# A change to a kernel

A Trainium2 kernel in raw Bass. Each change is traced through the code before it is run; then its result is given, and at the end why.

## The inputs

The reference program's inputs, by name, type and shape:

~~~text
L0_attn_x: float32 [2, 1024, 512]
L0_attn_Wq: float32 [512, 512]
L0_attn_bq: float32 [512]
L0_attn_Wk: float32 [512, 16]
L0_attn_bk: float32 [16]
L0_attn_Wv: float32 [512, 16]
L0_attn_bv: float32 [16]
L0_attn_Wo: float32 [512, 512]
L0_attn_bo: float32 [512]
L0_ffn_w_gate_up: float32 [2752, 512]
L0_ffn_w_down: float32 [512, 1376]
L1_attn_Wq: float32 [512, 512]
L1_attn_Wk: float32 [512, 128]
L1_attn_Wv: float32 [512, 128]
L1_attn_Wo: float32 [512, 512]
L1_ffn_W_base: float32 [512, 512]
L1_ffn_b_base: float32 [512]
L1_ffn_W_router: float32 [8, 512]
L1_ffn_lora_A: float32 [8, 16, 512]
L1_ffn_lora_B: float32 [8, 512, 16]
~~~

## The kernel

This version passes the check below. Parts that the changes do not touch are left out, as marked.

~~~python
from contextlib import ExitStack
import concourse.bass as bass
from concourse import mybir
ALU = mybir.AluOpType
ACT = mybir.ActivationFunctionType
BF16 = mybir.dt.bfloat16
F32 = mybir.dt.float32
F32R = mybir.dt.float32r
U32 = mybir.dt.uint32
AX_X = mybir.AxisListType.X
P = 128
B, N, D = 2, 1024, 512
T = B * N
TT = T // P
KC = D // P
CH = 512
NCH = T // CH
# ... lines 18 to 22 left out
TPC = CH // P
# ... lines 24 to 38 left out
HI_LAG = 2
# ... lines 40 to 44 left out
HALF = P // 2
XN_RING = [4, TT]
NX = TPC * HG
MAX_END = [1.0, 0.95]
LAST_MAX_END = [0.42, 0.0]
AHEAD = [6, NX]
FIRST_PROJ = [7, 2]
STEPS_PER_QUAD = 3
# ... lines 53 to 62 stand in the diff
    kts = TPC * (qc + 1) if causal else KT
    heads = (0, 2, 1, 3) if n == GROUPS - 1 and not causal else range(HG)
    return [(kt, h, max(0, kt - TPC * qc) * P if causal else 0) for kt in range(kts) for h in heads]
def weight_views(t, j):
    w = width_f(j)
    gu = KC * 2 * P
    return (t[:, 0:gu].rearrange("p (q c) -> p q c", c=P)[:, :, 0:w], t[0:w, gu:gu + D])
def row0(h):
# ... lines 71 to 81 left out
        before = [(n - 1, 1, None, None)] if n else []
# ... lines 83 to 86 left out
            for i, norm in enumerate(NORMS):
                first = first + r[0][2 + step * i:2 + step * (i + 1)] + [norm]
            first = first + r[0][2 + step * len(NORMS):]
        blocks.append(first[:2] + before + first[2:] + r[1][:2] + [(n, 0, None, None)] + r[1][2:])
    blocks[-1].append((B * NG - 1, 1, None, None))
    return blocks
def maxima_in_product(i, k, count):
    j = 4 * (i - FIRST_MAX_AT) + k - 1
# ... lines 95 to 102 stand in the diff
    w = max_width(causal, c, qt)
    return P if w == P else 2 * P if w == 2 * P else CH if w <= CH else 2 * CH
def masked_by_vector(causal, c):
    return causal and c > 0
def norms_through(causal):
    items = [item for block in max_blocks(causal) for item in block]
    return items.index(NORMS[-1]) + 1
def tail_ring():
# ... lines 111 to 113 left out
def build(nc, x, wq0, bq0, wk0, bk0, wv0, bv0, wo0, bo0, wgu, wdn, wq1, wk1, wv1, wo1,
          wbase, bbase, wrt, la, lb, rcos, rsin, out):
    ctx = ExitStack()
    with ctx:
        def sb(name, shape, dt=F32):
            return ctx.enter_context(nc.sbuf_tensor(name, shape, dt))
        def sem(name):
            return ctx.enter_context(nc.semaphore(name))
# ... lines 122 to 124 left out
        acc = sb("acc", [P, TT, D])
        xnT = sb("xnT", [P, KC, T])
# ... lines 127 to 139 left out
        stats = sb("stats", [P, TT, 6])
# ... lines 141 to 145 left out
        with ExitStack() as own:
# ... lines 147 to 154 left out
            x_hi = fb("x_hi", [P, 2, KC, CH], F32R)
            x_lo = fb("x_lo", [P, 2, KC, CH], F32R)
# ... lines 157 to 159 left out
        NQ = KC + 1
# ... lines 161 to 212 left out
        q32 = [region(CH) for _ in range(NQ)]
# ... lines 214 to 242 left out
        assert used[0] <= AR - 2 * KC * D
        ps = ctx.enter_context(nc.psum_tensor("ps", [P, 8 * CH], F32))
        def bank(i, n=1):
            return ps[:, i * CH:(i + n) * CH]
        def sems(l):
            names = (
                     "eps_done sqrt_done xn_ready xn_T xnT_ready acc_biased q_ready q32_ready rope_done hi_done rest_ready mid_done "
                     "lo_done p_masked v_ready v_done v_slot_ready s_ready p_ready pv_done o_copied x_ready "
# ... lines 251 to 257 stand in the diff
            S["q_out"] = [sem(f"q_out{m}_{l}") for m in range(NQ)]
            S["slot_in"] = [sem(f"slot_in{u}_{l}") for u in range(SLOTS)]
            S["m_in"] = [sem(f"m_in{c}_{l}") for c in range(QC)]
            S["o_out"] = [sem(f"o_out{c}_{l}") for c in range(QC)]
            S["raw_in"] = [sem(f"raw_in{i}_{l}") for i in range(2 - 2 * l)]
            S["stored"] = [sem(f"stored{i}_{l}") for i in range(8 * l)]
            S["wo_in"] = sem(f"wo_in_{l}")
            S["wf_in"] = sem(f"wf_in_{l}")
            S["wr_in"] = sem(f"wr_in_{l}")
# ... lines 267 to 272 stand in the diff
        swap = [i ^ 1 for i in range(32)]
        const_a = sem("const_a")
        const_b = sem("const_b")
        iota_done = sem("iota_done")
        sel_made = sem("sel_made")
        dve_chain = sem("dve_chain")
        KVW = [DH, NG * DH]
        V_STEPS = [NCH, TT]
        per_group = [sum(len(main_items(l == 1, c)) for c in range(QC)) for l in (0, 1)]
        group_quads = [n // HG for n in per_group]
# ... lines 283 to 288 stand in the diff
            def load_output_weight(l):
                sp.dma_start(w_o[:, :, :], (wo0, wo1)[l].rearrange("(k p) n -> p k n", p=P)).then_inc(L[l]["wo_in"], 16)
            def load_projections(l):
                S = L[l]
                wq, wk, wv = ((wq0, wk0, wv0), (wq1, wk1, wv1))[l]
                kw = KVW[l]
                r = "(k p) n -> p k n"
                sp.dma_start(w_q[:, :, :], wq.rearrange(r, p=P)).then_inc(S["wp_in"], 16)
# ... lines 297 to 304 left out
            def load_ffn0(js):
                S = L[0]
                for j in js:
# ... lines 308 to 310 left out
                    if j >= 2:
                        sp.wait_ge(S["w_ready"], j - 1)
                    for g in range(2):
                        sp.dma_start(gu[:, :, g, 0:w], wgu[:, g * F + j * P:g * F + j * P + w].rearrange("(k p) n -> p k n", p=P)).then_inc(S["raw_in"][j % 2], 16)
                    sp.dma_start(raw[0:w, GU:GU + D], wdn[j * P:j * P + w, :]).then_inc(S["raw_in"][j % 2], 16)
            def load_ffn1():
                S = L[1]
                r = "(k p) n -> p k n"
                sp.dma_start(w_ar[:, :, 0:E * R], la.rearrange(r, p=P)).then_inc(S["wr_in"], 16)
                sp.dma_start(w_ar[:, :, E * R:E * R + E], wrt.rearrange(r, p=P)).then_inc(S["wr_in"], 16)
                sp.dma_start(w_base, wbase.rearrange(r, p=P)).then_inc(S["wf_in"], 16)
# ... lines 322 to 328 stand in the diff
                    p = part1[m][:, s, :] if l else part0[m][:, s, :].bitcast(F32)
                    rows = slice(s * DH, (s + 1) * DH)
                    cols = slice(cc * CH, (cc + 1) * CH)
                    if m < KC:
                        h0 = b * H + m * (P // DH)
                        dst, src = qparts[l][h0:h0 + P // DH, rows, cols], p
                    elif l == 0:
                        dst, src = kparts[l][b:b + 1, rows, cols], p[0:DH, :]
# ... lines 337 to 380 left out
            def store_o(l, n, c):
# ... lines 382 to 384 left out
                for h in range(HG):
                    head = n % NG * HG + h
                    r = head % (P // DH) * DH
                    sp.dma_start(xnT[r:r + DH, head // (P // DH), b * N + c * CH:b * N + (c + 1) * CH],
# ... lines 389 to 391 left out
            def attention(l):
# ... lines 393 to 411 left out
                for n in range(GROUPS):
# ... lines 413 to 420 left out
                    store_o(l, n, 1)
                    if l == 0 and n == 2:
                        sp.wait_ge(S["q_ready"], NCH * NQ)
                        load_projections(1)
                    if l == 0 and n == GROUPS - 4:
                        sp.wait_ge(S["wo_ready"], 1)
                        load_output_weight(1)
# ... lines 428 to 434 stand in the diff
            load_projections(0)
            load_ffn0(range(W_SLOTS + 2, FT))
            for l in (0, 1):
                S = L[l]
                if l == 1:
                    sp.wait_ge(L[0]["y2_ready"], TT)
                    load_ffn1()
# ... lines 442 to 451 left out
        def _(pool):
# ... lines 453 to 471 left out
            for l in (0, 1):
                S = L[l]
                pool.wait_ge(S["lo_done"], NQ)
# ... lines 475 to 487 left out
                def low(c):
                    pool.wait_ge(S["xo_hi_done"], KC * (c + 1))
                    pool.tensor_tensor(xo_lo[:, c % 2, :, :], xnT[:, :, c * CH:(c + 1) * CH], xo_hi[:, c % 2, :, :].bitcast(F32),
                                       ALU.subtract).then_inc(S["xo_ready"], 1)
                at = 0
                for n in range(GROUPS):
                    for c in range(QC):
                        if c == 1 and 1 <= n <= TT // 2:
# ... lines 496 to 498 left out
                            for t in (2 * n - 2, 2 * n - 1):
                                pool.tensor_tensor(acc[:, t, :], acc[:, t, :], bias_o[:, :], ALU.add).then_inc(S["acc_biased"], 1)
                        if (n, c) == (GROUPS - 5, 0):
                            pool.wait_ge(S["wo_hi_done"], KC)
                            pool.tensor_tensor(wo_lo[:, :, :], w_o[:, :, :], wo_hi[:, :, :].bitcast(F32), ALU.subtract).then_inc(S["wo_ready"], 1)
# ... lines 504 to 522 left out
        def _(act):
            for l in (0, 1):
# ... lines 525 to 528 left out
                def copy_T(g):
                    for t in range(g * TPC, (g + 1) * TPC):
                        act.wait_ge(S["xn_T"], t + 1)
                        src = bank(T_BANKS[t % 4] if l else 4 + t % 4)
                        act.activation(xnT[:, :, t * P:(t + 1) * P], src.rearrange("p (k q) -> p k q", k=KC), ACT.Copy).then_inc(S["xnT_ready"], 1)
                def copy_hl(g):
                    for t in range(g * TPC, (g + 1) * TPC):
                        act.wait_ge(S["hl_ready"], t + 1)
                        act.activation(hl[:, t, :], bank(3 + t % 4)[:, 0:E * R + E], ACT.Copy).then_inc(S["hl_sb"], 1)
# ... lines 538 to 541 left out
                    copy_T(1)
                    copy_T(2)
                    deviation(1, 3)
                    copy_hl(0)
                    copy_T(3)
                    for g in range(1, NCH):
                        copy_hl(g)
                if l == 0:
# ... lines 550 to 555 stand in the diff
                        if r and n < W_SLOTS - 1:
                            act.wait_ge(S["slot_free"], (W_SLOTS - 1) * NCH * (r - 1) + (W_SLOTS - 1) * (NCH - 1) + n + 1)
                        elif r:
                            act.wait_ge(S["y_ready"], TT * r)
                        for raw, hi in zip(weight_views(w_raw[:, j % 2, :], j), weight_views(w_hi[:, n, :], j)):
                            act.activation(hi, raw, ACT.Copy).then_inc(S["whi_done"], 1)
                    def gate(r, c, n):
                        j = ROUNDS[r][n]
                        w = width_f(j)
                        act.wait_ge(S["gu_ready"], NCH * W_SLOTS * r + c * len(ROUNDS[r]) + n + 1)
                        act.activation(sil[0:w, n % 2, :], bank(n % 2)[0:w, :], ACT.Silu).then_inc(S["silu_done"], 1)
# ... lines 567 to 573 stand in the diff
                    for r, js in enumerate(ROUNDS):
                        for c in range(NCH):
                            after = c == NCH - 1 and r < len(ROUNDS) - 1
                            gate(r, c, 0)
                            if r == 0 and c < NCH - 1:
                                copy_T(c + 1)
                            x_high(c + 1)
                            gate(r, c, 1)
# ... lines 582 to 585 left out
                            if len(js) > 2:
                                gate(r, c, 2)
                            if after:
                                for j in ROUNDS[r + 1][1:]:
                                    w_high(j)
                else:
                    act.wait_ge(S["gap_done"], 1)
                    act.activation(egap, gap, ACT.Exp).then_inc(S["egap_done"], 1)
# ... lines 594 to 600 stand in the diff
                    dst = part1[m][0:rows, 0, :] if l else part0[m][0:rows, 0, :]
# ... lines 602 to 614 stand in the diff
                    src = bank(i % 3)
                    if l == 0:
                        rows = 2 * DH if m == KC else P
                        bias = bias_q[:, m:m + 1] if m < KC else bias_kv[:, 0:1]
                        high(i, src, bias if m < KC else bias_kv[0:DH, 0:1])
                        act.activation(q32[m][0:rows, :], src[0:rows, :], ACT.Identity, bias=bias).then_inc(S["q32_ready"], 1)
                    else:
                        act.activation(q32[m], src, ACT.Copy).then_inc(S["q32_ready"], 1)
                def split(i):
                    if HI_LAG <= i < NCH * NQ + HI_LAG:
                        high_roped(i - HI_LAG)
                    if i > HI_LAG:
                        middle(i - HI_LAG - 1)
                def copy_hwT(t):
                    act.wait_ge(S["hwT_ready"], t + 1)
                    act.activation(hwT[:, t % HWT_RING, :], bank(7)[:, 0:P], ACT.Copy).then_inc(S["hwT_sb"], 1)
                def copy_v(t):
                    b, kt = divmod(t, KT)
                    act.wait_ge(S["v_ready"], t + 1)
                    src = bank(7)[:, 0:KVW[1]].rearrange("p (h d) -> p h d", h=NG)
                    act.activation(v_all[:, b * NG:(b + 1) * NG, kt, 0:DH], src, ACT.Copy).then_inc(S["v_done"], 1)
                if l == 0:
                    for i in range(NCH * NQ):
                        whole(i)
                else:
                    for i in range(NQ):
                        whole(i)
                    copy_hwT(0)
                    copied = NQ
                    for t in range(TT):
# ... lines 645 to 660 stand in the diff
                act.sem_inc(S["p_ready"], SP_RING)
                def xo_high(c, k):
                    if c < QC:
                        act.wait_ge(S["x_done"], norms_through(l == 1))
                    else:
                        act.wait_ge(S["on_ready"], (c - QC) * KC + k + 1)
                        act.wait_ge(S["y2_ready"], (c - 1) * TPC)
                    act.activation(xo_hi[:, c % 2, k, :], xnT[:, k, c * CH:(c + 1) * CH], ACT.Copy).then_inc(S["xo_hi_done"], 1)
                def attend():
                    local = 0
                    halves = 0
                    def copy_o(n, c, through):
                        act.wait_ge(S["pv_done"], through + PQ)
                        act.wait_ge(S["o_out"][c], (n + 1) * O_BYTES)
                        act.activation(o_sb[c], bank(7), ACT.Copy).then_inc(S["o_copied"], 1)
                    before = None
                    for n in range(GROUPS):
                        for c in range(QC):
                            for i, (kt, h, q0) in enumerate(main_items(l == 1, c, n)):
# ... lines 680 to 685 stand in the diff
                                if i == COPY_AT and before:
                                    copy_o(*before)
                                if n == GROUPS - 6 and c == 0 and h == 0:
                                    if kt == 0:
                                        act.wait_ge(S["wo_in"], 16)
                                    if kt < KC:
                                        act.activation(wo_hi[:, kt, :], w_o[:, kt, :], ACT.Copy).then_inc(S["wo_hi_done"], 1)
                                if n == GROUPS - 2 and h == 0 and halves < 2 * KC:
                                    xo_high(*divmod(halves, KC))
                                    halves += 1
                            before = (n, c, local // HG)
# ... lines 697 to 700 left out
                        xo_high(c, k)
                    if l == 0 and c == QC:
                        deviation(1, 0)
        @block.vector
        def _(dve):
            made = [0]
            def chained(ins):
                ins.then_inc(dve_chain, 1)
# ... lines 709 to 720 stand in the diff
                wait_chain()
                dve.tensor_scalar(var[:, q], mv[:, q, 1], EPS, None, ALU.add).then_inc(S["eps_done"], 1)
            def normalise(l, g):
                S = L[l]
                ts = range(g * TPC, (g + 1) * TPC)
                q = slice(g * TPC, (g + 1) * TPC)
                dve.wait_ge(S["sqrt_done"], g + 1)
                chained(dve.reciprocal(rstd[:, q], std[:, q]))
                wait_chain()
                chained(dve.tensor_tensor(nwt[:, q], rstd[:, q], rstd[:, q], ALU.mult))
                wait_chain()
                chained(dve.tensor_tensor(std[:, q], nwt[:, q], var[:, q], ALU.mult))
                wait_chain()
                chained(dve.tensor_scalar(nwt[:, q], std[:, q], -0.5, 1.5, ALU.mult, ALU.add))
                wait_chain()
                chained(dve.tensor_tensor(std[:, q], rstd[:, q], nwt[:, q], ALU.mult))
                wait_chain()
                for t in ts:
                    if t >= XN_RING[l]:
                        dve.wait_ge(S["xn_T"], t - XN_RING[l] + 1)
                    dve.tensor_scalar(xn[l][t % XN_RING[l]], acc[:, t, :], mv[:, t, 0:1], std[:, t:t + 1], ALU.subtract,
                                      ALU.mult).then_inc(S["xn_ready"], 1)
            for l in (0, 1):
                S = L[l]
                if l == 0:
                    def x_low(i):
                        c = i % NCH
# ... lines 748 to 753 stand in the diff
                        last = None
                        for raw, hi, lo in zip(weight_views(w_raw[:, j % 2, :], j), weight_views(w_hi[:, n, :], j),
                                               weight_views(w_lo[:, n, :], j)):
                            last = dve.tensor_tensor(lo, raw, hi.bitcast(F32), ALU.subtract)
                        last.then_inc(S["w_ready"], 1)
                    def hidden(r, c, n):
                        w = width_f(ROUNDS[r][n])
                        i = NCH * W_SLOTS * r + c * len(ROUNDS[r]) + n + 1
                        dve.wait_ge(S["silu_done"], i)
                        dve.tensor_tensor(hid[0:w, n % 2, :], sil[0:w, n % 2, :], bank(2 + n % 2)[0:w, :], ALU.mult).then_inc(S["prod_done"], 1)
                        dve.wait_ge(S["prod_done"], i)
                        dve.tensor_copy(h_hi[0:w, n % 2, :], hid[0:w, n % 2, :]).then_inc(S["hhi_done"], 1)
                        dve.wait_ge(S["hhi_done"], i)
                        dve.tensor_tensor(h_lo[0:w, n % 2, :], hid[0:w, n % 2, :], h_hi[0:w, n % 2, :].bitcast(F32),
                                          ALU.subtract).then_inc(S["hid_done"], 1)
# ... lines 769 to 780 stand in the diff
                    for r, js in enumerate(ROUNDS):
                        for c in range(NCH):
                            after = c == NCH - 1 and r < len(ROUNDS) - 1
                            hidden(r, c, 0)
                            hidden(r, c, 1)
                            if r == 0 and c < 2:
                                first_moments(c + 2)
                            if r < len(ROUNDS) - 1 or c < NCH - 1:
                                x_low(NCH * r + c + 1)
# ... lines 790 to 795 left out
                            for t in range(c * TPC, (c + 1) * TPC):
                                dve.wait_ge(S["y_ready"], TT * r + t + 1)
                                dve.tensor_tensor(acc[:, t, :], acc[:, t, :], bank(4 + t % TPC), ALU.add).then_inc(S["y_evac"], 1)
# ... lines 799 to 803 left out
                else:
# ... lines 805 to 811 left out
                    dve.tensor_tensor(gap, top[:, :, 1], top[:, :, 0], ALU.subtract).then_inc(S["gap_done"], 1)
# ... lines 813 to 842 left out
                        dve.tensor_tensor(hw[:, t, :].rearrange("p (e r) -> p e r", e=E),
                                          hl[:, t, 0:E * R].rearrange("p (e r) -> p e r", e=E), g, ALU.mult).then_inc(S["hw_done"], 1)
                if l:
                    dve.wait_ge(rope_in, 32)
                def take_v(c):
                    dve.wait_ge(S["v_ready"], c + 1)
                    src = bank(7)[:, 0:2 * DH * TPC].rearrange("p (t d) -> p t d", t=TPC)
# ... lines 850 to 856 stand in the diff
                    wait_chain()
                    chained(dve.tensor_tensor(q32[m], q32[m], rope_cos[:, pos], ALU.mult))
                    chained(dve.tensor_tensor(rest[m], rest[m], rope_sin[:, pos], ALU.mult))
# ... lines 860 to 877 stand in the diff
                    src = bank(3 + 2 * (j % 2), 2)
                    dve.wait_ge(S["x_ready"], j + 1)
                    if n is None:
                        o = xnT[:, h:h + 2, c * CH:(c + 1) * CH]
                        dve.tensor_tensor(o, o, src.rearrange("p (k q) -> p k q", k=2), ALU.mult).then_inc(S["x_done"], 1)
                        return
                    if qt is not None:
# ... lines 885 to 892 left out
                    dve.scalar_tensor_tensor(low, src[0:NX, 0:P], -1.0, hi if l else hi.bitcast(F32), ALU.mult,
                                             ALU.subtract).then_inc(S["m_ready"], 1)
# ... lines 895 to 911 left out
                def base_evac(t):
                    dve.wait_ge(S["b_ready"], t + 1)
                    dve.tensor_tensor(acc[:, t, :], acc[:, t, :], bank(3 + t % 4), ALU.add).then_inc(S["b_evac"], 1)
                def roped(i):
                    if i < NCH * NQ:
                        rope(i)
                    if HI_LAG <= i < NCH * NQ + HI_LAG:
                        remainder(i - HI_LAG)
                    if i > HI_LAG:
                        lowest(i - HI_LAG - 1)
                first = max_blocks(l == 1)[0]
                count = min(first.index((0, 0, None, None)) + AHEAD[l] - 1, len(first))
                if l:
                    for t in range(TT):
                        for r in ROPES[t][:-1]:
                            roped(r)
                        base_evac(t)
                        roped(ROPES[t][-1])
# ... lines 930 to 937 stand in the diff
                            for j in maxima_in_product(i, k, count):
# ... lines 939 to 948 stand in the diff
                        dve.wait_ge(S["o_out"][c % QC], (groups + 1) * O_BYTES)
                    dve.reciprocal(inv[:, c0:c1, :], inv[:, c0:c1, :]).then_inc(S["inv_ready"], 1)
                for n, block_ in enumerate(max_blocks(l == 1)):
                    if n == GROUPS - 4:
                        invert(0, QC, NG)
                    for item in block_[done if n == 0 else 0:]:
                        maximum(done, *item)
                        done += 1
                ring = tail_ring()
                def norm(c):
                    for k in range(KC):
                        r = ring.index(("norm", c, k))
                        dve.wait_ge(S["norm_ready"], c - QC + 1)
                        o = xnT[:, k, c * CH:(c + 1) * CH]
                        dve.tensor_tensor(o, o, bank(3 + r % 4), ALU.mult).then_inc(S["on_ready"], 1)
                def low(c):
                    dve.wait_ge(S["xo_hi_done"], KC * (c + 1))
                    dve.tensor_tensor(xo_lo[:, c % 2, :, :], xnT[:, :, c * CH:(c + 1) * CH], xo_hi[:, c % 2, :, :].bitcast(F32),
                                      ALU.subtract).then_inc(S["xo_ready"], 1)
                def evac(t0, t1):
                    for t in range(t0, t1):
# ... lines 970 to 972 left out
                        if l == 0:
                            dve.tensor_tensor(acc[:, t, :], acc[:, t, :], src, ALU.add).then_inc(S["y2_evac"], 1)
                        else:
                            if t >= 8:
                                dve.wait_ge(S["stored"][t % 8], 16)
                            dve.tensor_tensor(res[t % 8], acc[:, t, :], src, ALU.add).then_inc(S["y2_evac"], 1)
# ... lines 979 to 1008 left out
        def _(pe):
# ... lines 1010 to 1014 left out
            for l in (0, 1):
                S = L[l]
                def transpose_x(t):
                    pe.wait_ge(S["xn_ready"], t + 1)
                    if t >= 4:
                        pe.wait_ge(S["xnT_ready"], t - 3)
# ... lines 1021 to 1024 left out
                if l == 0:
                    for t in range(TPC):
                        transpose_x(t)
                    pe.sem_inc(S["hid_done"], 1)
                    pe.sem_inc(S["y_evac"], 1)
                    def chunk_of_round(r, js, c):
                        p = c % 2
                        base = NCH * W_SLOTS * r + c * len(js)
                        def down(n):
                            w = width_f(js[n])
                            pe.wait_ge(S["hid_done"], base + n + 2)
                            if n == 0:
                                pe.wait_ge(S["y_evac"], TT * r + c * TPC + 1)
                                pe.wait_ge(S["xnT_ready"], min(TT, (c + 2) * TPC))
                            for t in range(TPC):
                                q = slice(t * P, (t + 1) * P)
                                last = passes(bank(4 + t), h_hi[0:w, n % 2, q], h_lo[0:w, n % 2, q], w_hi[0:w, n, GU:GU + D],
                                              w_lo[0:w, n, GU:GU + D], n == 0, n == len(js) - 1)
                                if n == len(js) - 1:
# ... lines 1044 to 1056 stand in the diff
                            last.then_inc(S["gu_ready"], 1)
                            if n == 0 and r == 0 and c < NCH - 1:
                                pe.wait_ge(S["y_evac"], c * TPC + 1)
                                for t in range((c + 1) * TPC, (c + 2) * TPC):
                                    transpose_x(t)
                            if n >= 1:
                                down(n - 1)
                        down(len(js) - 1)
# ... lines 1065 to 1067 left out
                else:
                    def lora_in(g):
                        for t in range(g * TPC, (g + 1) * TPC):
                            pe.wait_ge(S["xnT_ready"], t + 1)
# ... lines 1072 to 1075 left out
                            for k in range(KC):
                                last = pe.matmul(bank(3 + t % 4)[:, 0:E * R + E], xnT[:, k, t * P:(t + 1) * P], w_ar[:, k, :],
# ... lines 1078 to 1088 left out
                    def base_product(t):
                        if t >= 4:
                            pe.wait_ge(S["b_evac"], t - 3)
                        for k in range(KC):
                            pe.matmul(bank(3 + t % 4), xnT[:, k, t * P:(t + 1) * P], w_base[:, k, :], start=(k == 0), stop=False)
# ... lines 1094 to 1119 left out
                def tail_step(step):
                    unit, k = divmod(step, KC)
# ... lines 1122 to 1147 left out
                starts = [sum(len(b) for b in blocks[:n]) for n in range(GROUPS)]
# ... lines 1149 to 1197 left out
                        at.append(before + (0 if causal else cost * k0 // w))
                        before += cost if closes else 0
                    return [OFFSET[l] + a * MAX_END[l] * group_items / max(1, before) for a in at]
                def first_piece(piece):
                    j, n = piece[:2]
                    if n is not None and j == starts[n] and piece[-2]:
                        pe.wait_ge(S["slot_in"][n % SLOTS], (n // SLOTS + 1) * (16 * 12))
                if l == 0:
# ... lines 1206 to 1212 stand in the diff
                        pe.wait_ge(S["y_evac"], TT * len(ROUNDS) + 1)
                    for t in range(TPC):
                        last = pe.transpose(bank(7)[:, 2 * DH * t:2 * DH * (t + 1)], q32[KC][0:2 * DH, t * P:(t + 1) * P],
                                            ident[0:2 * DH, 0:2 * DH])
                    last.then_inc(S["v_ready"], 1)
                def value_product(t):
                    pe.wait_ge(*((S["v_done"], t) if t else (S["hwT_sb"], TT)))
                    for k in range(KC):
                        last = pe.matmul(bank(7)[:, 0:kw], xnT[:, k, t * P:(t + 1) * P], w_kv[:, k, kw:2 * kw],
# ... lines 1222 to 1228 stand in the diff
                        wide = P if m < KC or l else 2 * kw
                        w = w_q[:, k, m * P:(m + 1) * P] if m < KC else w_kv[:, k, 0:wide]
                        last = pe.matmul(bank(i % 3)[0:wide, :], w, xnT[:, k, c * CH:(c + 1) * CH],
                                         start=(k == 0), stop=(k == KC - 1))
                    if k1 == KC:
                        last.then_inc(S["q_ready"], 1)
                first = pieces(0, 0, cut(0))
                count = min(cut(0), len(blocks[0]))
# ... lines 1237 to 1239 left out
                        todo.sort(key=lambda piece: piece[5])
                    for piece in todo:
                        if piece[0] == 0 and piece[-2]:
                            pe.wait_ge(S["slot_in"][0], 16 * 12)
                            pe.wait_ge(*((S["b_evac"], TT) if l else (S["y_evac"], TT * len(ROUNDS) + 1)))
                        max_piece(*piece)
                if l == 0:
                    for i in range(NCH * NQ):
# ... lines 1248 to 1256 stand in the diff
                        product(i)
                        base_product(i)
                    for i in range(3, NQ):
                        product(i)
                    transpose_hw(0)
                    for t in range(TT):
                        if t < TT - 1:
                            transpose_hw(t + 1)
# ... lines 1265 to 1277 stand in the diff
                    pending = []
                    local = 0
                    masked = 0
                    def pv_quad():
                        quad = [pending.pop(0) for _ in range(HG)]
                        pe.wait_ge(S["p_ready"], quad[-1][0] + 1 + SP_RING)
                        if quad[-1][1]:
                            pe.wait_ge(S["p_masked"], quad[-1][1])
# ... lines 1286 to 1291 left out
                    for n in range(GROUPS):
# ... lines 1293 to 1300 left out
                            steps = [a * LAST_MAX_END[l] for a in pace(todo)]
                            tail_at = 0
                        done = 0
                        i_g = 0
                        for c in range(QC):
                            items = main_items(causal, c, n)
                            nkt = len(items) // HG
                            for i, (kt, h, q0) in enumerate(items):
# ... lines 1309 to 1314 stand in the diff
                                    mm = pe.matmul(bank(slot)[:, q0:CH], k_slot1[u][0:ROWS[1] + MROWS, kt * P:(kt + 1) * P],
                                                   q_slot1[u][0:ROWS[1] + MROWS, c, h, q0:CH], start=True, stop=True)
                                else:
                                    r = row0(h)
                                    mm = pe.matmul(bank(slot)[:, q0:CH], k_slot[u][r:r + ROWS[0] + MROWS, kt * P:(kt + 1) * P].bitcast(F32R),
                                                   q_slot[u][r:r + ROWS[0] + MROWS, c, h % 2, q0:CH].bitcast(F32R), start=True, stop=True,
                                                   tile_position=(r, 0))
                                mm.then_inc(S["s_ready"], 1)
                                pending.append((local, masked, n, c, kt, h, q0, nkt))
                                local += 1
                                i_g += 1
                                while done < len(todo) and (steps[done] < i_g or i_g == group_items):
# ... lines 1327 to 1336 left out
                    while pending:
# ... lines 1338 to 1375 left out
~~~

## The check

Each version is built for the chip and then run in the instruction-level simulator with its race detector on. The run must end, and the outputs must be finite and agree with the reference within bounds. A version can fail by a data race, a semaphore race, a deadlock, NaN or inf, wrong values, a read of memory that it has not written, or a refusal by the build. The simulator fills memory that was never written with NaN and refuses most reads of bytes that still belong to an earlier tile. The race detector takes semaphore waits and drains, with what follows from them, as order. Queue order serves between TensorE's matmuls and transposes, except in the row-tile case below; on another engine it does not order a compute instruction's write after an earlier compute instruction's read, whatever the distance. It also counts as data races, when nothing orders them, two engines on one PSUM bank and 32-partition quadrant, reads included; two matmuls from different row tiles of one tiling mode into one bank and quadrant; and two Pool instructions in which different Q7 cores both read or both write the same 16 partitions, the cores being counted from each operand's start partition. A wait on an engine's compute instruction covers its earlier compute instructions. Most reads of SBUF or PSUM bytes last written under another tensor's name are refused, padding included.

## Change 1, to the kernel above

~~~diff
--- before.py
+++ after.py
@@ -53,10 +53,14 @@
 O_BYTES = 128
 T_BANKS = (0, 1, 2, 7)
 HWT_RING = 8
-ROPES = [[0, 1], [2], [3, 4], [5], [6, 7], [8], [9, 10], [11], [12], [13], [14], [15], [16], [17], [18], [19]]
+ROPES = [[0, 1], [2, 3], [4], [5, 6], [7], [8, 9], [10, 11], [12, 13], [14], [15, 16], [17], [18], [19], [20], [21], [22]]
+PRODUCTS = [[5], [6, 7], [8], [9, 10], [11], [12, 13], [14], [15, 16], [17], [18, 19], [], [], [], [], [], []]
 FIRST_MAX_AT = 13
 ROWS_AT = [17, 20]
 LOAD_AT = [13, 17]
+def block_of(i):
+    c, r = divmod(i, KC + 1)
+    return c, (r + KC) % (KC + 1)
 def width_f(j):
     return min(P, F - j * P)
 def main_items(causal, qc, n=0):
@@ -95,8 +99,8 @@
     return range(j, min(j + 2, count)) if i >= FIRST_MAX_AT and k % 2 else range(0)
 def maxima_behind_value(t, count):
     return range(t * count // TT, (t + 1) * count // TT)
-def product_behind(t):
-    return range(KC + 1 + t, KC + 2 + t) if KC + 1 + t < NCH * (KC + 1) else range(0)
+def products_through(t):
+    return KC + 1 + sum(len(p) for p in PRODUCTS[:t + 1])
 def max_width(causal, qc, qt):
     return (TPC * qc + qt + 1) * P if causal else N
 def segment(causal, c, qt):
@@ -251,7 +255,7 @@
                      "x_done mhi_done m_ready inv_ready norm_ready on_ready y2_ready y2_evac wo_hi_done "
                      "wo_ready xo_hi_done xo_ready ").split()
             names += ((
-                     "gu_ready silu_done prod_done hhi_done hid_done whi_done w_ready xhi_done xc_ready slot_free y_ready "
+                     "gu_ready silu_done prod_done hhi_done hid_done whi_done w_ready xhi_done xc_ready x0_hi x0_lo slot_free y_ready "
                      "y_evac ").split(), (
                      "hl_ready hl_sb gap_done egap_done hw_done hwT_ready hwT_sb b_ready b_evac ").split())[l]
             S = {n: sem(f"{n}_{l}") for n in names}
@@ -267,6 +271,7 @@
             S["wp_in"] = sem(f"wp_in_{l}")
             return S
         L = [sems(0), sems(1)]
+        x0_in = [sem(f"x0_in{t}") for t in range(TPC)]
         x_in = [sem(f"x_in{g}") for g in range(NCH)]
         rope_in = sem("rope_in")
         bias_in = [sem("bias_in0"), sem("bias_in1")]
@@ -283,6 +288,9 @@
         block = ctx.enter_context(nc.Block())
         @block.sync
         def _(sp):
+            def load_first_x():
+                for t in range(TPC):
+                    sp.dma_start(acc[:, t, :], x[t * P:(t + 1) * P, :]).then_inc(x0_in[t], 16)
             def load_x(g):
                 sp.dma_start(acc[:, g * TPC:(g + 1) * TPC, :],
                              x[g * CH:(g + 1) * CH, :].rearrange("(t p) d -> p t d", p=P)).then_inc(x_in[g], 16)
@@ -322,7 +330,7 @@
                 sp.dma_start(w_lb, lb).then_inc(S["wf_in"], 16)
             def store_parts(l, i):
                 S = L[l]
-                c, m = divmod(i, NQ)
+                c, m = block_of(i)
                 b, cc = divmod(c, QC)
                 sp.wait_ge(S["lo_done"], i + 1)
                 for s in range(PARTS[l]):
@@ -428,7 +436,10 @@
                         sp.wait_ge(S["acc_biased"], TT)
                         sp.dma_start(bias_o[:, :], bbase.partition_broadcast(P)).then_inc(bias_in[1], 16)
             for g in range(NCH):
-                load_x(g)
+                if g:
+                    load_x(g)
+                else:
+                    load_first_x()
                 if g < W_SLOTS:
                     load_ffn0([g])
             load_ffn0(range(W_SLOTS, W_SLOTS + 2))
@@ -550,6 +561,10 @@
                     def x_high(c):
                         act.wait_ge(S["xnT_ready"], min(TT, (c + 1) * TPC))
                         act.activation(x_hi[:, c % 2, :, :], xnT[:, :, c % NCH * CH:(c % NCH + 1) * CH], ACT.Copy).then_inc(S["xhi_done"], 1)
+                    def x_high_first():
+                        act.wait_ge(S["xnT_ready"], TPC)
+                        for k in range(KC):
+                            act.activation(x_hi[:, 0, k, :], xnT[:, k, 0:CH], ACT.Copy).then_inc(S["xhi_done" if k == KC - 1 else "x0_hi"], 1)
                     def w_high(j):
                         r, n = divmod(j, W_SLOTS)
                         act.wait_ge(S["raw_in"][j % 2], 48 * (j // 2 + 1))
@@ -567,7 +582,7 @@
                     deviation(0, 0)
                     w_high(0)
                     copy_T(0)
-                    x_high(0)
+                    x_high_first()
                     w_high(1)
                     deviation(0, 1)
                     w_high(2)
@@ -594,7 +609,7 @@
                 if l == 0:
                     act.wait_ge(S["wp_in"], 16 * 6)
                 def high(i, src, bias):
-                    c, m = divmod(i, NQ)
+                    c, m = block_of(i)
                     rows = DH if (m == KC and l == 0) else P
                     if c:
                         act.wait_ge(S["q_out"][m], c * (16 * PARTS[l]))
@@ -602,13 +617,13 @@
                     act.activation(dst, src[0:rows, :], ACT.Identity, bias=bias).then_inc(S["hi_done"], 1)
                 def high_roped(i):
                     act.wait_ge(S["rope_done"], i + 1)
-                    high(i, q32[i % NQ], 0.0)
+                    high(i, q32[block_of(i)[1]], 0.0)
                 def middle(i):
-                    m = i % NQ
+                    m = block_of(i)[1]
                     act.wait_ge(S["rest_ready"], i + 1)
                     act.activation(part1[m][:, 1, :], rest[m], ACT.Copy).then_inc(S["mid_done"], 1)
                 def whole(i):
-                    c, m = divmod(i, NQ)
+                    c, m = block_of(i)
                     if c:
                         act.wait_ge(S["rest_ready"] if l else S["lo_done"], i - NQ + 1)
                     act.wait_ge(S["q_ready"], i + 1)
@@ -645,16 +660,15 @@
                         if t < TT - 1:
                             copy_hwT(t + 1)
                         for r in ROPES[t]:
-                            while copied < NCH * NQ and copied < NQ + t and copied <= r + 2:
+                            while copied < products_through(t - 1) and copied <= r + 2:
                                 whole(copied)
                                 copied += 1
                             split(r)
                     for t in range(TT):
                         copy_v(t)
-                        if t < HI_LAG + 1:
-                            split(NCH * NQ + t)
                 group_items = per_group[l]
-                act.wait_ge(S["lo_done"], NCH * NQ)
+                if l:
+                    act.wait_ge(S["lo_done"], NCH * NQ)
                 act.wait_ge(S["v_ready"], V_STEPS[l])
                 for c in range(QC):
                     act.sem_inc(S["o_out"][c], O_BYTES)
@@ -680,6 +694,8 @@
                                 act.wait_ge(S["s_ready"], local + 1)
                                 if h == 0:
                                     act.wait_ge(S["pv_done"], local // HG + 1)
+                                if l == 0 and local < KC:
+                                    act.wait_ge(S["lo_done"], NCH * NQ - KC + 1 + local)
                                 act.activation(prob[local % P_RING][:, q0:CH], bank(local % SP_RING)[:, q0:CH],
                                                ACT.Exp, scale=SCALE).then_inc(S["p_ready"], 1)
                                 local += 1
@@ -709,12 +725,16 @@
                 made[0] += 1
             def wait_chain():
                 dve.wait_ge(dve_chain, made[0])
+            def tile_stats(g):
+                for t in range(g * TPC, (g + 1) * TPC):
+                    chained(dve.bn_stats(stats[:, t, :], acc[:, t, :]))
             def moments(l, g):
+                tile_stats(g)
+                aggregate(l, g)
+            def aggregate(l, g):
                 S = L[l]
                 ts = range(g * TPC, (g + 1) * TPC)
                 q = slice(g * TPC, (g + 1) * TPC)
-                for t in ts:
-                    chained(dve.bn_stats(stats[:, t, :], acc[:, t, :]))
                 wait_chain()
                 for t in ts:
                     chained(dve.bn_aggr(mv[:, t, :], stats[:, t, :]))
@@ -748,6 +768,11 @@
                         dve.wait_ge(S["xhi_done"], i + 1)
                         dve.tensor_tensor(x_lo[:, c % 2, :, :], xnT[:, :, c * CH:(c + 1) * CH], x_hi[:, c % 2, :, :].bitcast(F32),
                                           ALU.subtract).then_inc(S["xc_ready"], 1)
+                    def x_low_first():
+                        for k in range(KC):
+                            dve.wait_ge(*((S["xhi_done"], 1) if k == KC - 1 else (S["x0_hi"], k + 1)))
+                            dve.tensor_tensor(x_lo[:, 0, k, :], xnT[:, k, 0:CH], x_hi[:, 0, k, :].bitcast(F32),
+                                              ALU.subtract).then_inc(S["xc_ready" if k == KC - 1 else "x0_lo"], 1)
                     def w_low(j):
                         n = j % W_SLOTS
                         dve.wait_ge(S["whi_done"], 2 * (j + 1))
@@ -769,12 +794,17 @@
                     def first_moments(g):
                         dve.wait_ge(x_in[g], 16)
                         moments(0, g)
-                    first_moments(0)
+                    for t in range(TPC):
+                        dve.wait_ge(x0_in[t], 16)
+                        chained(dve.bn_stats(stats[:, t, :], acc[:, t, :]))
+                    aggregate(0, 0)
                     normalise(0, 0)
                     w_low(0)
-                    first_moments(1)
+                    dve.wait_ge(x_in[1], 16)
+                    tile_stats(1)
                     dve.wait_ge(S["xnT_ready"], TPC)
-                    x_low(0)
+                    x_low_first()
+                    aggregate(0, 1)
                     w_low(1)
                     normalise(0, 1)
                     w_low(2)
@@ -850,7 +880,7 @@
                     k0 = c % QC * TPC
                     dve.tensor_copy(v_all[:, c // QC, k0:k0 + TPC, 0:DH], src[:, :, DH:2 * DH]).then_inc(S["v_done"], 1)
                 def rope(i):
-                    c, m = divmod(i, NQ)
+                    c, m = block_of(i)
                     pos = slice(c % QC * CH, (c % QC + 1) * CH)
                     dve.wait_ge(S["q32_ready"], i + 1)
                     chained(dve.stream_shuffle(rest[m], q32[m], swap))
@@ -860,18 +890,18 @@
                     wait_chain()
                     dve.tensor_tensor(q32[m], q32[m], rest[m], ALU.add).then_inc(S["rope_done"], 1)
                 def lower(i):
-                    m = i % NQ
+                    m = block_of(i)[1]
                     rows = DH if m == KC else P
                     dve.wait_ge(S["hi_done"], i + 1)
                     dve.wait_ge(S["q32_ready"], i + 1)
                     dve.tensor_tensor(part0[m][0:rows, 1, :], q32[m][0:rows, :], part0[m][0:rows, 0, :].bitcast(F32),
                                       ALU.subtract).then_inc(S["lo_done"], 1)
                 def remainder(i):
-                    m = i % NQ
+                    m = block_of(i)[1]
                     dve.wait_ge(S["hi_done"], i + 1)
                     dve.tensor_tensor(rest[m], q32[m], part1[m][:, 0, :], ALU.subtract).then_inc(S["rest_ready"], 1)
                 def lowest(i):
-                    m = i % NQ
+                    m = block_of(i)[1]
                     dve.wait_ge(S["mid_done"], i + 1)
                     dve.tensor_tensor(part1[m][:, 2, :], rest[m], part1[m][:, 1, :], ALU.subtract).then_inc(S["lo_done"], 1)
                 def maximum(j, n, c, qt, h):
@@ -930,8 +960,6 @@
                     for t in range(TT):
                         for j in maxima_behind_value(t, count):
                             maximum(j, *first[j])
-                        if t < HI_LAG + 1:
-                            roped(NCH * NQ + t)
                 else:
                     for i in range(NCH * NQ):
                         for k in range(KC):
@@ -939,10 +967,9 @@
                                 maximum(j, *first[j])
                             if k == 1 and i:
                                 lower(i - 1)
-                        if i >= NQ and i % NQ == 0:
-                            take_v(i // NQ - 1)
+                        if i % NQ == 1:
+                            take_v(i // NQ)
                     lower(NCH * NQ - 1)
-                    take_v(NCH - 1)
                 done = count
                 def invert(c0, c1, groups):
                     for c in range(c0, c1):
@@ -1044,13 +1071,16 @@
                                     last.then_inc(S["y_ready"], 1)
                             if n < len(js) - 1:
                                 last.then_inc(S["slot_free"], 1)
-                        pe.wait_ge(S["xc_ready"], NCH * r + c + 1)
+                        if r or c:
+                            pe.wait_ge(S["xc_ready"], NCH * r + c + 1)
                         for n, j in enumerate(js):
                             w = width_f(j)
                             pe.wait_ge(S["w_ready"], j + 1)
                             pe.wait_ge(S["hid_done"], base + max(1, n))
                             for g in range(2):
                                 for k in range(KC):
+                                    if r == c == n == g == 0:
+                                        pe.wait_ge(*((S["xc_ready"], 1) if k == KC - 1 else (S["x0_lo"], k + 1)))
                                     f0 = (2 * k + g) * P
                                     last = passes(bank(2 * g + n % 2)[0:w, :], w_hi[:, n, f0:f0 + w], w_lo[:, n, f0:f0 + w],
                                                   x_hi[:, p, k, :], x_lo[:, p, k, :], k == 0, k == KC - 1)
@@ -1206,7 +1236,7 @@
                     pe.wait_ge(S["hid_done"], NCH * FT + 1)
                 kw = KVW[l]
                 def transpose_v(c):
-                    pe.wait_ge(S["q32_ready"], (c + 1) * NQ)
+                    pe.wait_ge(S["q32_ready"], c * NQ + 1)
                     if c:
                         pe.wait_ge(S["v_done"], c)
                     else:
@@ -1222,7 +1252,7 @@
                                          start=(k == 0), stop=(k == KC - 1))
                     last.then_inc(S["v_ready"], 1)
                 def product(i, k0=0, k1=KC):
-                    c, m = divmod(i, NQ)
+                    c, m = block_of(i)
                     if i >= 3 and k0 == 0:
                         pe.wait_ge(S["q32_ready"], i - 2)
                     for k in range(k0, k1):
@@ -1248,9 +1278,8 @@
                         for k in range(KC):
                             product(i, k, k + 1)
                             first_maxima(maxima_in_product(i, k, count))
-                        if i >= NQ and i % NQ == 0:
-                            transpose_v(i // NQ - 1)
-                    transpose_v(NCH - 1)
+                        if i % NQ == 1:
+                            transpose_v(i // NQ)
                 else:
                     pe.wait_ge(S["wf_in"], 16 * 2)
                     for i in range(3):
@@ -1265,13 +1294,12 @@
                         lora_product(t)
                         if t < TT - 3:
                             base_product(t + 3)
-                        for i in product_behind(t):
+                        for i in PRODUCTS[t]:
                             product(i)
                     for t in range(TT):
                         value_product(t)
                         first_maxima(maxima_behind_value(t, count))
                 pe.wait_ge(S["v_done"], V_STEPS[l])
-                pe.wait_ge(S["q32_ready"], NCH * NQ)
                 pe.sem_inc(S["o_copied"], 1)
                 pe.sem_inc(S["pv_done"], PQ)
                 def attend():
@@ -1309,6 +1337,8 @@
                                 if i == 0:
                                     pe.wait_ge(S["m_in"][c], (n + 1) * (16 * M_DMAS[l]))
                                 slot = local % SP_RING
+                                if local < 2:
+                                    pe.wait_ge(S["q32_ready"], NCH * NQ - 1 + local)
                                 pe.wait_ge(S["p_ready"], local + 1)
                                 masked += causal and kt >= TPC * c
                                 if causal:
~~~

### Trace

1. The hunks, in order.
 - `ROPES` now runs 0..22 over 16 trips. `PRODUCTS` and `block_of` are new, and `products_through` replaces `product_behind`.
 - Semaphores `x0_hi`, `x0_lo` and four `x0_in` are added. `load_first_x` splits the first `acc` load into four DMAs.
 - `store_parts`, `high`, `high_roped`, `middle`, `whole`, `rope`, `lower`, `remainder`, `lowest` and `product` index by `block_of`.
 - `x_high_first`, `x_low_first` and the PE waits split chunk 0 of `x_hi`/`x_lo` by k.
 - ACT's `lo_done` wait becomes layer-1-only, with a per-item wait for layer 0. The tail `split` and `roped` calls go.
 - `moments` splits into `tile_stats` and `aggregate`.
 - `transpose_v`/`take_v` move to `i % NQ == 1`. PE's wait for all of `q32_ready` becomes a wait at `local < 2`.

2. `block_of`: i=0 gives (0,4), i=1 gives (0,0), i=4 gives (0,3), i=5 gives (1,4), i=19 gives (3,3). Each (c,m) appears once, and item i-5 has the same m one chunk earlier. So `whole`'s waits at `i - NQ + 1` still name the previous user of `q32[m]`. `high` waits `q_out[m]` for c earlier stores, counted per m. Every printed site was converted, SP included.

3. First x load: `acc[:, t, :]` from rows t*128 up matches the old `(t p)` layout. DVE waits `x0_in[t]` at 16 before each `bn_stats`. `aggregate(0, 0)` starts with `wait_chain`, covering all four. `x_in[0]` now has no increment. The printed waits use `x_in[1]` and `first_moments(c + 2)`, that is 2 and 3. Any wait in omitted lines cannot be seen. Printed semaphore names total about 143 plus two per slot, against the 256 on the core, of which some are reserved.

4. Does the split chunk hold? ACT increments `x0_hi` for k=0,1,2 and `xhi_done` for k=3. DVE waits `x0_hi` 1,2,3, then `xhi_done` 1. It increments `x0_lo` three times and `xc_ready` once. PE at r=c=n=g=0 waits `x0_lo` 1,2,3, then `xc_ready` 1, each before its matmuls; g=1 comes later in that queue. Later counts (`xhi_done` i+1, `xc_ready` NCH*r+c+1) are unchanged.

5. Could the startup cycle? DVE: `w_low(0)`, `tile_stats(1)`, `x_low_first`, `aggregate(0,1)`, `w_low(1)`. ACT: `w_high(0)`, `copy_T(0)`, `x_high_first`, `w_high(1)`, `deviation(0, 1)`. The second deviation needs `aggregate(0,1)`, which needs only `x_high_first`, issued earlier. No cycle. `stats` of group 1 is covered by `aggregate`'s `wait_chain`.

6. Layer 0 V path. `transpose_v(c)` follows product 5c+1 and waits `q32_ready` 5c+1, so whole(5c), m=KC, has written `q32[KC]`. Is that tile overwritten while PE reads it? whole(5c+5) waits `q_ready` 5c+6, an increment of a PE matmul issued after the transposes, and PE completes in issue order. Bank 7 reuse waits `v_done` c, and the first use waits for all of `y_evac`. `take_v(c)` on DVE sits at i=5c+1, after that trip's maxima and lower(i-1), in the same relative order as PE. At c=3 both are at i=16, and lower(15) needs only ACT's whole(15). That does not hang. The early `v_all` write at i=1 follows `v_ready`, which follows all FFN evacuation and PE work.

7. PSUM handover to attention. Products use banks i%3: item 18 in bank 0, 19 in bank 1, 17 in bank 2. PE waits `q32_ready` 19 at local 0 and 20 at local 1. ACT's reads of bank i%3 precede or are the `q32_ready` instruction. With a ring of three (its constant is left out; maxima use 3..6, PV uses 7) each bank is free. Layer 1 counts 20 items likewise.

8. ACT's exps in layer 0 wait `lo_done` 17+local for local 0..3. These are lower(16..19), with m=0..3. If `prob[m]` overlays `q32[m]`, as the counts suggest, each reader is done. `q32[KC]` is item 15, read by lower(15), before `lo_done` 17, and by `transpose_v(3)`, before `v_ready` 4; ACT awaits both. Later locals follow `lo_done` 20. The allocation lines are left out.

9. Layer 1: can PE, ACT and DVE wait in a ring? ACT's `copied` after t=0..10, with thresholds 5,6,8,9,11,12,14,15,17,18,20 and `copied <= r + 2`, is 5,6,7,9,10,12,14,15,17,18,20. PE's product i needs whole(i-3):
 - t=2: 8 needs 5, done at ACT t=1.
 - t=3: 9,10 need 6,7. whole(7) is ACT t=3's first, needing `rest_ready` 3 from roped(4), after base_evac(2), already fed by lora_product(2).
 - t=5: 12,13 need 9,10. whole(10) at r=8 needs roped(7), after base_evac(4).
 - t=7: 15,16 need 12,13, both at ACT t=6.
 - t=9: 18,19 need 15,16, done at ACT t=8.
 
 rope(r) finds whole(r) copied throughout: at t=7 r=13 with 15 copied, at t=9 r=16 with 18. whole(16) at r=14 needs `rest_ready` 12, from roped(13) at t=7.

10. Are the tails complete? split(22) runs middle(19), roped(22) runs lowest(19), and split(21) runs high_roped(19). All now lie in the t loop, so removing the later calls loses nothing. DVE reuse of `rest[m]`: lowest(0) in roped(3) precedes rope(4), whose `wait_chain` covers it before rope(5)'s shuffle. ACT's middle(0) was awaited through `mid_done`.

11. A side effect: lowest(16) runs in roped(19), now at t=12 rather than 15, so `lo_done` 17 no longer implies that the LoRA products are over. If SP's slot load at `LOAD_AT[1]` overlays LoRA memory and relied on that, it would race. SP's waits there and the regions are left out, so no verdict rests on them. PE's own use waits `b_evac` TT.

12. `w_kv` is now read by product(0) rather than first by product(4). PE's wait for the weights is in omitted lines. ACT waits all six `wp_in` transfers in layer 0, and a partial count over DMAs sharing that semaphore would be unsound already.

13. Weighing: no printed line yields a fault. The riskiest new access is the early score matmul into banks 0 and 1, closed by `pe.wait_ge(S["q32_ready"], NCH * NQ - 1 + local)`. Next is the early exp write, closed by the `lo_done` wait. The residue is a data race through step 11's overlay. The forecast is a pass.

Verdict before the run: it passes the check (chance of passing: 80 in 100).

### Result

The version passed the check. It also gave the right result on a Trainium2 chip.

## Why change 1 passed

A near version failed with a semaphore race:

~~~text
SemaphoreRace: DVE (I-7670) waits for semaphore $233 x_in0 >= 16, which can be met by SP (I-52) (incremented it to 16) and also by SP (I-55) (incremented it to 64): on hardware the wait may pass after either.
~~~

From that version to this one:

~~~diff
--- before.py
+++ after.py
@@ -272,4 +272,5 @@
             return S
         L = [sems(0), sems(1)]
+        x0_in = [sem(f"x0_in{t}") for t in range(TPC)]
         x_in = [sem(f"x_in{g}") for g in range(NCH)]
         rope_in = sem("rope_in")
@@ -290,5 +291,5 @@
             def load_first_x():
                 for t in range(TPC):
-                    sp.dma_start(acc[:, t, :], x[t * P:(t + 1) * P, :]).then_inc(x_in[0], 16)
+                    sp.dma_start(acc[:, t, :], x[t * P:(t + 1) * P, :]).then_inc(x0_in[t], 16)
             def load_x(g):
                 sp.dma_start(acc[:, g * TPC:(g + 1) * TPC, :],
@@ -795,5 +796,5 @@
                         moments(0, g)
                     for t in range(TPC):
-                        dve.wait_ge(x_in[0], 16 * (t + 1))
+                        dve.wait_ge(x0_in[t], 16)
                         chained(dve.bn_stats(stats[:, t, :], acc[:, t, :]))
                     aggregate(0, 0)
~~~

The easiest place to break is the first load of `acc`, now four DMAs issued back to back on one queue. What holds is `.then_inc(x0_in[t], 16)`, paired with `dve.wait_ge(x0_in[t], 16)` before each `bn_stats`. Each semaphore has one increment source, so 16 can only mean that tile t has landed.

The near version put all four DMAs on `x_in[0]` and waited `16 * (t + 1)`. Its message names that pair: DVE's wait for `x_in0 >= 16` can be met by SP (I-52), bringing it to 16, and also by SP (I-55), bringing it to 64. The rule comes from the message and from the Trainium skill's page on DMA: a DMA's 16 counts come from engines that finish independently. With several DMAs in flight on one semaphore, a later one's counts can fill a threshold while an earlier tile is incomplete. `bn_stats` could then read stale bytes of `acc`. That damage is not run on a chip.

The other reorderings keep their counts. `block_of` visits each pair once. `product(i)` waits `q32_ready` at `i - 2`. The first two score matmuls wait for 19 and 20 before writing banks 0 and 1.

The trace in hindsight. The forecast was right. Step 3 met the deciding place, `x0_in[t]` at 16 for each tile, but did not say why four semaphores are needed; step 12 gives that rule only for `wp_in`. The semaphore count of about 143 plus two per slot and the `copied` sequence in step 9 both stand. Step 7 leaned on an unprinted ring constant, step 8 on a guessed overlay of `prob` on `q32`, step 11 on SP's unprinted slot loads and step 12 on PE's unprinted weight wait. The pass settles these for the simulator. The chip run shows right results only, so it proves no ordering there.

To carry over. When one DMA load is split into several that are consumed piece by piece, check that each piece awaited separately has its own semaphore, or that each later increment of a shared one is ordered after the wait or after the increments the wait counted; with the DMAs in flight together, cumulative thresholds on a shared one do not identify which piece has landed.
